# A change to a kernel

A Trainium2 kernel in raw Bass. Each change is traced through the code before it is run; then its result is given, and at the end why.

## The kernel

This version passes the check below. Parts that the changes do not touch are left out, as marked.

~~~python
from contextlib import ExitStack
import concourse.bass as bass
from concourse import mybir
F32 = mybir.dt.float32
F32R = mybir.dt.float32r
ALU = mybir.AluOpType
ACT = mybir.ActivationFunctionType
AX = mybir.AxisListType
P = 128
C = 4
T = 512
NT = T // P
BANKS = 8
NEG = -1.0e30
EPS = 1e-5
DEPTH_A, DH_A, LOC, BUCKET = 4, 16, 4, 64
NB_A = T // BUCKET
HID_A = 4 * P
HEADS_R, D_R, QG = 16, 8, 8
GROUPS = T // QG
TILES = C * GROUPS
# ... lines 22 to 30 stand in the diff
DEPTH_W, HEADS_W, D_W, WIN = 2, 8, 64, 64
PAIRS = HEADS_W // 2
HID_W, HT_W = 341, 3
TAPS, DFT = 256, 384
FT = DFT // P
def columns(parts):
    at, out = 0, {}
    for name, width in parts:
        out[name] = (at, width)
        at += width
    return out, at
CONST, CONST_W = columns([
    ("ident", 128), ("mean", 128), ("ones", 128), ("pair_ones", 128), ("own_query", 128), ("fold", 128),
# ... lines 44 to 50 left out
WE, WE_W = columns([("experts", EXPERTS * P), ("gate", EXPERTS), ("be", P), ("bg", EXPERTS)])
WR, WR_W = columns([("q", 128), ("k", 128), ("v", 128), ("o", 128), ("bq", 1), ("bk", 1), ("bv", 1), ("bo", 1)])
# ... lines 53 to 58 left out
SLOT = max(WA_W, WE_W, WR_W, WW_W, WH_W)
LOADS = ["A0", "A1", "A2", "A3", "E", "R0", "E", "R1", "W0", "W1", "H", "W0", "W1"]
class Step:
    def __init__(self, kind, n, k, load, stream, norm, updated, shift, affine, rotations, c=0, w=0, i=0, half=0, which=0, conv=0,
                 x="", pt=0, hp=0, src="", via="", dst="", gain=None, table=None, name="", u=0, tile=None):
        self.kind, self.n, self.k = kind, n, k
        self.load, self.stream, self.norm, self.shift = load, stream, norm, shift
# ... lines 66 to 68 left out
        self.half, self.which, self.conv = half, which, conv
        self.x, self.pt, self.hp = x, pt, hp
        self.src, self.via, self.dst = src, via, dst
# ... lines 72 to 110 left out
def make_plan():
    plan, seen, released = [], {}, []
    banks, before, newest = [], [], [-1] * BANKS
    state = {"tile": 0, "stream": 0, "load": -1, "pool": range(BANKS)}
    lane_norm, lane_shift, lane_stream = [-1] * C, [-1] * C, [0] * C
    def add(kind, load=None, **more):
        n = seen.get(kind, 0)
        seen[kind] = n + 1
        lane = more.get("c", 0)
# ... lines 120 to 123 left out
        step = Step(kind, n, state["tile"], load=state["load"] if load is None else load, stream=state["stream"],
                    norm=lane_norm[lane], updated=tuple(lane_stream),
                    shift=lane_shift[lane], affine=seen.get("affine", 0),
# ... lines 127 to 143 left out
    def weights():
# ... lines 145 to 210 left out
        norm(src="outer", via="stream", dst="normed", gain=None, table=None)
# ... lines 212 to 222 left out
        norm(src="outer", via="stream", dst="normed", gain=None, table=None)
# ... lines 224 to 228 left out
    def stage_w():
# ... lines 230 to 235 left out
        for layer in range(DEPTH_W):
# ... lines 237 to 239 left out
            slot, newest_in = [], {}
# ... lines 241 to 265 left out
            for j in range(len(units) + 4):
                c, at = divmod(j, lane_units)
# ... lines 268 to 278 left out
                if 2 <= j <= len(units) + 1:
                    lane, i, hp = units[j - 2]
                    add("w_turn", c=lane, i=i, hp=hp)
                if 3 <= j <= len(units) + 2:
                    lane, i, hp = units[j - 3]
# ... lines 284 to 321 left out
        norm(src="outer", via="stream", dst="normed", gain=None, table=None)
# ... lines 323 to 335 left out
    norm(src="outer", via="stream", dst="inner", gain=None, table=None)
# ... lines 337 to 341 left out
    norm(src="outer", via="stream", dst="inner", gain=None, table=None)
    stage_w()
    stage_h()
    norm(src="outer", via="stream", dst="inner", gain=None, table=None)
# ... lines 346 to 351 left out
        self.which, self.G, self.g = which, G, G % BATCH
        self.at = which * TILES + G
        self.batch = G // BATCH
        self.lane, self.block = divmod(self.batch, NT)
        self.group = BATCH * self.block + self.g
        self.nk = NT if which else self.block + 1
        self.slot = G // QG % 3
        self.cols = slice(QG * (G % QG), QG * (G % QG + 1))
# ... lines 360 to 362 left out
def hybrid_network(nc, ins, scratch, out):
    plan, released, bank_of, tile_before = make_plan()
    ctx = ExitStack()
    with ctx:
        def sb(name, shape, dtype=F32):
            return ctx.enter_context(nc.sbuf_tensor(name, shape, dtype))
        sems = {}
        def sem(name):
            if name not in sems:
                sems[name] = ctx.enter_context(nc.semaphore(name))
            return sems[name]
        bank = [ctx.enter_context(nc.psum_tensor(f"bank{b}", [P, T], F32)) for b in range(BANKS)]
# ... lines 375 to 382 left out
        slots = [sb(f"slot{s}", [P, SLOT]) for s in range(2)]
# ... lines 384 to 394 left out
        def carve(*shape):
            size = 1
            for s in shape:
                size *= s
            a = place[0][:, cursor[0]:cursor[0] + size]
            cursor[0] += size
            assert cursor[0] <= place[1], cursor[0]
            if len(shape) == 1:
                return a
            names = "abcd"[:len(shape)]
            return a.rearrange(f"p ({' '.join(names)}) -> p {' '.join(names)}",
                               **{n: s for n, s in zip(names[1:], shape[1:])})
# ... lines 407 to 413 left out
        TA = carve(2, 2, T)
# ... lines 415 to 427 left out
        rank = carve(16, 8)
        GS = carve(16, 8)
        GST = carve(C * T)
        ACC = carve(2, NT, P)
        cursor[0] = 0
# ... lines 433 to 439 stand in the diff
        cursor[0], place = 0, [halves, WORK_W - LOW]
        A4, AX4 = carve(2, 2, T), carve(2, 2, T)
        B4 = carve(2, T)
        EK_HI, EK_LO = carve(ET_W), carve(ET_W)
        place = [work, WORK_W]
        position_heads = shifted
        key_table = work[:, LOW + 2048:LOW + 2048 + ET_W]
        ET8 = work[0:D_R, LOW + 2048 + ET_W:LOW + 2048 + ET_W + 2 * T]
# ... lines 448 to 453 stand in the diff
        VW = carve(2, NT, T)
        R1, RS, R2 = carve(3, T), carve(3, T), carve(3, T)
        SW, PW = carve(2, 2, 256), carve(3, 2, 256)
        TW = carve(2, T)
        AW = carve(PAIRS, T)
# ... lines 459 to 475 left out
        def k_(name):
            a, w = CONST[name]
            return const[:, a:a + w]
        ident = k_("ident")
        eps_col = k_("eps")
        def wt(step, table_, name, lo=0, width=None):
            a, w = table_[name]
            s = slots[step.load % 2]
            return s[:, a + lo:a + lo + (w if width is None else width)]
        def bc(ap, shape):
            return ap.broadcast_to(shape)
# ... lines 487 to 491 left out
        def tile_of(k):
            return bank[bank_of[k]]
        block = ctx.enter_context(nc.Block())
        def source_ready(eng, s, c):
            if s.via == "shift":
                eng.wait_ge(sem("shift_done"), C * s.shift + c + 1)
            elif s.via == "norm":
                eng.wait_ge(sem("norm_done"), C * (s.norm - (s.kind == "norm_mean")) + c + 1)
            else:
                eng.wait_ge(sem("stream_done"), s.updated[c])
        def reached(eng, name, count):
# ... lines 503 to 511 stand in the diff
                yield T_, st
        def batch_after(T_, lag):
            k, rest = divmod(T_ - lag, BATCH)
            return k if rest == 0 and 0 <= k < BATCHES else None
        def folds_before(which, T_):
            return sum(lag + BATCH * k < T_ for lag in FOLDS[which] for k in range(BATCHES))
        def weights_here(eng, s):
            eng.wait_ge(sem(f"slot{s.load % 2}_loaded"), 16 * (s.load // 2 + 1))
        @block.sync
        def _(sp):
            stage_ends = {}
            for s in plan:
                if s.load >= 0 and s.kind not in ("weights", "tables"):
                    stage_ends[s.load] = s.stream + (s.kind in ("fold", "a_mlp", "expert_out", "r_out", "w_mlp", "h_out"))
            def tables(s):
                if s.which < 2:
                    w = s.which
                    if w == 1:
                        sp.wait_ge(sem("r_head_copied"), BATCHES)
# ... lines 531 to 533 left out
                    sp.dma_start(ET8[0:D_R, lo:lo + rows], ins["embk"][w]).then_inc(sem("embk_loaded"), 16)
# ... lines 535 to 537 left out
                    sp.dma_start(padded[0:first, :], bc(embv[0:1, :], [first, D_R])).then_inc(sem("embv_padded"), 16)
                    sp.dma_start(padded[first:first + rows, :], embv).then_inc(sem("embv_padded"), 16)
                    last = 2 * T - 1 - first - rows
                    sp.dma_start(padded[first + rows:2 * T - 1, :], bc(embv[rows - 1:rows, :], [last, D_R]))\
                        .then_inc(sem("embv_padded"), 16)
                    sp.wait_ge(sem("embk_widened"), 2 * w + 2)
                    for j in range(2 * QG):
                        shift = QG - 1 - j % QG
                        sp.dma_start(key_table[D_R * j:D_R * j + D_R, :], ET8[0:D_R, shift:shift + ET_W])\
                            .then_inc(sem("key_table"), 16)
                    sp.wait_ge(sem("embv_padded"), 48 * (w + 1))
                    sp.dma_start(value_table, bass.AP(padded.tensor, EV_LO * D_R, [[D_R, P], [1, EV_W * D_R]]))\
                        .then_inc(sem("value_table"), 16)
                    sp.dma_start(far_before, bass.AP(padded.tensor, 0, [[0, P], [1, QG * D_R]]))\
                        .then_inc(sem("value_table"), 16)
                    sp.dma_start(far_after, bass.AP(padded.tensor, (2 * T - 1 - QG) * D_R, [[0, P], [1, QG * D_R]]))\
                        .then_inc(sem("value_table"), 16)
                else:
                    sp.wait_ge(sem("r_head_copied"), 2 * BATCHES)
                    sp.dma_start(table[:, 6144:8192], ins["rotary"]).then_inc(sem("rotary_loaded"), 16)
                    sp.dma_start(table[:, 0:6144], ins["dft"]).then_inc(sem("dft_loaded"), 16)
            def weights(s):
                if s.load >= 2:
                    sp.wait_ge(sem("stream_done"), stage_ends[s.load - 2])
                src = ins["w" + s.name]
                sp.dma_start(slots[s.load % 2][:, 0:src.shape[1]], src).then_inc(sem(f"slot{s.load % 2}_loaded"), 16)
            def w_rotate(s):
                sp.wait_ge(sem("w_sin"), s.n + 1)
                step = D_W // 2
                for a in range(0, P, step):
                    to = a ^ step
                    sp.dma_start(R2[to:to + step, s.n % 3, :], RS[a:a + step, s.n % 3, :]).then_inc(sem(f"w_swapped{s.n % 3}"), 16)
# ... lines 570 to 588 left out
        def _(pe):
# ... lines 590 to 594 left out
            def mm(o, l, r, start=True, stop=True):
                return pe.matmul(o, l, r, start=start, stop=stop)
# ... lines 597 to 608 left out
            def norm_mean(s):
                source_ready(pe, s, s.c)
                mm(take(s.k)[:, :], k_("mean"), streams[s.src][:, s.c, :]).then_inc(tile_full, 1)
            def norm_scale(s):
                pe.wait_ge(sem("norm_squared"), s.n + 1)
                mm(take(s.k)[:, :], k_("mean"), squared[:, s.c, :]).then_inc(tile_full, 1)
# ... lines 615 to 625 left out
            def a_context(s):
# ... lines 627 to 634 left out
                for u in range(1, NB_A):
                    dst = o[0:64, (u - 1) * 65:u * 65]
# ... lines 637 to 694 left out
            def gate(s):
                o = take(s.k)
                for c in range(C):
                    pe.wait_ge(sem("norm_done"), C * s.norm + c + 1)
                    for a in range(NT):
                        dst = o[:, (c * NT + a) * 8:(c * NT + a + 1) * 8]
                        mm(dst, normed[:, c, a * P:(a + 1) * P], wt(s, WE, "gate"), stop=False)
                        last = mm(dst, k_("ones")[0:1, :], wt(s, WE, "bg")[0:1, :], start=False)
                last.then_inc(tile_full, 1)
            def gate_turn(s):
                pe.wait_ge(sem("gate_done"), s.n + 1)
                for c in range(C):
                    o = take(s.k + c)
                    for a in range(NT):
                        last = pe.transpose(o[0:8, a * P:(a + 1) * P], GS[:, c * NT + a, :], ident)
# ... lines 710 to 715 left out
            def expert_out(s):
# ... lines 717 to 720 left out
                for a in range(NT):
                    last = mm(o[:, a * P:(a + 1) * P], ACC[:, s.c % 2, a, :], ident, start=False, stop=(a == NT - 1))
# ... lines 723 to 732 left out
            def core(s):
                for k in s.tile:
                    name, count = released[k]
                    pe.wait_ge(sem(name), count)
                pe.wait_ge(sem("r_q_copied"), C * (s.which + 1))
                pe.wait_ge(sem("r_keys_split"), C * (s.which + 1))
                pe.wait_ge(sem("r_values_copied"), C * (s.which + 1))
# ... lines 740 to 745 stand in the diff
                    if t.g % 4 == 0:
                        Q = t.at // 4
# ... lines 748 to 754 stand in the diff
                            last = mm(bank[6][:, :], exact_("repeat")[:, to:to + P], rows_[:, half, Q % 2, :],
                                      start=(half == 0), stop=(half == 1))
                        last.then_inc(sem("r_repeated"), 1)
                def scores(t):
                    Q, o = t.at // 4, bank[t.G % 2]
                    reached(pe, "r_exp", t.at - 1)
                    mine = slice((t.g % 4) * P, (t.g % 4 + 1) * P)
                    for half, keys_ in ((0, KR_HI), (0, KR_LO), (1, KR_HI)):
                        mm(o[:, 0:t.nk * P], A4[:, half, Q % 2, mine], keys_[:, t.lane, 0:t.nk * P],
                           start=(half == 0 and keys_ is KR_HI), stop=False)
                    pe.wait_ge(sem("r_diagonal"), Q + 1)
                    at_table = (T - QG) - t.group * QG
                    for half in range(2):
                        last = mm(o[:, 0:t.nk * P], B4[:, Q % 2, mine], two_tables[half][:, at_table:at_table + t.nk * P],
                                  start=False, stop=(half == 1 and s.which == 1))
                    if s.which == 0:
                        last = mm(o[:, (t.nk - 1) * P:t.nk * P], exact_("causal_query"),
                                  exact_("causal_rows")[:, P - QG - QG * t.g:2 * P - QG - QG * t.g], start=False)
# ... lines 773 to 789 stand in the diff
                        elif apart > 1:
                            rows_ = far_after
# ... lines 792 to 800 stand in the diff
                    if not (0 <= k < BATCHES and part < QG):
                        return
                    lane, block = divmod(k, NT)
                    nk = NT if s.which else block + 1
                    two = sorted((2 * k % 3, (2 * k + 1) % 3))
                    moving = PT[:, two[0]:two[1] + 1:two[1] - two[0]]
                    steps = [(b, i) for b in range(nk) for i in range(4)]
                    if part == 0:
                        pe.wait_ge(sem("r_values_spread"), 4 * (C * s.which + lane) + 4)
                        reached(pe, "r_head_copied", BATCHES * s.which + k)
                    for b, i in steps[-(-part * len(steps) // QG):-(-(part + 1) * len(steps) // QG)]:
                        for strip in range(4):
                            last = mm(bank[7][32 * strip:32 * strip + 32, 0:P], VS[:, b, strip, i, :], moving[:, :, b, 4 * strip + i, :],
                                      start=((b, i) == steps[0]), stop=((b, i) == steps[-1]))
                        if (b, i) == steps[-1]:
                            last.then_inc(sem("r_values"), 1)
                def fold(T_):
                    for half, lag in enumerate(FOLDS[s.which]):
                        k = batch_after(T_, lag)
                        if k is None:
                            continue
                        pe.wait_ge(sem("r_chosen"), base + BATCH * k + QG * (half + 1))
                        if s.which == 0:
                            at_half = halves_of(k)[half]
                            for i in range(4):
                                for strip in range(4):
                                    last = mm(bank[7][32 * strip:32 * strip + 32, at_half:at_half + 64],
# ... lines 828 to 851 stand in the diff
                if s.which:
                    last = mm(o, wt(s, WR, "o"), position_heads[:, s.c, :], start=False)
                last.then_inc(tile_full, 1)
            def w_rotate(s):
                pe.wait_ge(sem("shift_done"), C * s.shift + s.c + 1)
                mm(take(s.k)[:, :], wt(s, WW, s.x, s.pt * P, P), shifted[:, s.c, :]).then_inc(tile_full, 1)
            def w_length(s):
                pe.wait_ge(sem("w_squared"), s.n + 1)
                mm(take(s.k)[:, :], k_("pair_ones"), SQW[:, s.which, :]).then_inc(tile_full, 1)
            def w_value(s):
                mm(take(s.k)[:, :], shifted[:, s.c, s.i * P:(s.i + 1) * P], wt(s, WW, "v")).then_inc(tile_full, 1)
            def w_scores(s):
                pe.wait_ge(sem("w_scaled"), 8 * (s.n // 16) + 2 * s.hp + 2)
                lo = 0 if s.i else WIN
                for a in range(2):
                    rows_ = slice(D_W * a, D_W * a + D_W)
                    mm(take(s.k + a)[:, WIN + lo:256], QW[rows_, s.hp, s.i * P:(s.i + 1) * P],
                       KW[rows_, s.hp, s.i * P - WIN + lo:(s.i + 1) * P]).then_inc(tile_full, 1)
            def w_turn(s):
                pe.wait_ge(sem("w_weighed"), s.n + 1)
                o = take(s.k)
                for a in range(2):
                    for blk in range(0 if s.i else 1, 2):
                        last = pe.transpose(o[:, (2 * a + blk) * P:(2 * a + blk + 1) * P],
                                            PW[:, s.n % 3, a, blk * P:(blk + 1) * P], ident)
# ... lines 877 to 939 left out
            def h_forward(s):
# ... lines 941 to 959 left out
            parts = dict(weights=lambda s: weights_here(pe, s), enter=enter, leave=leave, norm_mean=norm_mean, norm_scale=norm_scale, a_project=a_project, a_context=a_context,
                         a_scores=a_scores, a_turn=a_turn, a_values=a_values, a_out=a_out, a_mlp=a_mlp, gate=gate, gate_turn=gate_turn,
                         expert=expert, expert_out=expert_out, r_project=r_project, core=core, r_out=r_out,
                         w_rotate=w_rotate, w_length=w_length, w_value=w_value, w_scores=w_scores, w_turn=w_turn,
# ... lines 964 to 970 left out
        def _(act):
# ... lines 972 to 979 left out
            def norm_scale(s):
                variance = full(s.k)[:, :]
                act.activation(variance, variance, ACT.Ln, bias=eps_col[:, 0:1]).then_inc(sem("norm_log"), 1)
                act.wait_ge(sem("norm_log"), s.n + 1)
                act.activation(squared[:, s.c, :], variance, ACT.Exp, scale=-0.5).then_inc(sem("norm_rstd"), 1)
            def a_project(s):
# ... lines 986 to 993 left out
                act.activation(EE[:, :, :], EB[:, :, :], ACT.Exp).then_inc(sem("a_linear_exp"), 1)
            def a_context(s):
                copy(QT[0:64, :], full(s.k)[0:64, :]).then_inc(sem("a_q_turned"), 1)
            def a_scores(s):
                i, lo = s.i % 2, (0 if s.w else P)
                for h in range(LOC):
                    act.wait_ge(sem("a_scored"), LOC * s.n + h + 1)
                    last = act.activation(PA[:, i, h, lo:256], SA[:, i, h, lo:256], ACT.Exp, scale=-1.0,
                                          bias=small_a[:, s.i % 4, h:h + 1], accum_out=small_a[:, 4 + s.i % 4, h:h + 1])
                last.then_inc(sem("a_exp"), 1)
            def a_turn(s):
                i = s.i % 2
                src, dst = full(s.k), TA[:, i, 0, :]
                if s.w:
                    copy(dst, src[:, :]).then_inc(sem("a_turned_act"), 1)
                else:
                    copy(dst.rearrange("p (a b t) -> p a b t", a=2, b=2)[:, :, 1, :],
                         src[:, :].rearrange("p (a b t) -> p a b t", a=2, b=2)[:, :, 1, :]).then_inc(sem("a_turned_act"), 1)
            def a_out(s):
                copy(AT, full(s.k)[:, :]).then_inc(sem("a_heads"), 1)
            def a_mlp(s):
                for j in range(4):
                    act.activation(HB[:, s.c, j, :], full(s.k + j)[:, :], ACT.Gelu, bias=wt(s, WA, "b1", j, 1))\
                        .then_inc(sem("a_gelu"), 1)
                act.preload_act_table_set("natural_log_exp_and_others")
            def gate(s):
                act.wait_ge(sem("gate_shifted"), s.n + 1)
                act.activation(GE, GL, ACT.Exp).then_inc(sem("gate_exp"), 1)
# ... lines 1022 to 1024 left out
            def r_project(s):
                act.wait_ge(tile_full, s.k + 2)
                keys_ = KR_HI[:, s.c, :]
                if s.which == 0:
                    act.activation(keys_, tile_of(s.k + 1)[:, :], ACT.Identity, scale=float(D_R) ** -0.5)\
                        .then_inc(sem("r_keys_copied"), 1)
                else:
                    act.activation(keys_, tile_of(s.k + 1)[:, :], ACT.Identity, bias=wt(s, WR, "bk"))\
# ... lines 1033 to 1035 left out
            def core(s):
                def turned(t):
                    act.wait_ge(sem("r_turned"), t.at + 1)
                    m = t.G // QG
                    if t.G % QG == 0 and m >= 3:
                        act.wait_ge(sem("r_values"), BATCHES * s.which + (m - 3) // 2 + 1)
                    copy(PT[:, t.slot, 0:t.nk, :, t.cols].rearrange("p b h q -> p b q h"),
                         bank[2 + t.G % 2][:, 0:t.nk * P].rearrange("p (b q h) -> p b q h", b=t.nk, q=QG))\
                        .then_inc(sem("r_turn_copied"), 1)
# ... lines 1045 to 1055 stand in the diff
                full(s.k)
                act.activation(SQW[:, s.which, :], tile_of(s.k)[:, :], ACT.Square).then_inc(sem("w_squared"), 1)
            def w_length(s):
                act.wait_ge(tile_full, s.k + 1)
                act.activation(tile_of(s.k)[:, :], tile_of(s.k)[:, :], ACT.Ln, bias=eps_col[:, 1:2], scale=2.0 ** 30)\
                    .then_inc(sem("w_log"), 1)
                act.wait_ge(sem("w_log"), s.n + 1)
                reached(act, "w_scaled", s.n - s.i + 1)
                act.activation(RNW[:, s.which, :], tile_of(s.k)[:, :], ACT.Exp, bias=eps_col[:, 2:3], scale=-0.5)\
# ... lines 1065 to 1067 left out
            def w_scores(s):
                lo = 64 if s.i else P
                for a in range(2):
                    act.wait_ge(sem("w_scored"), 2 * s.n + a + 1)
                    last = act.activation(PW[:, s.n % 3, a, lo:256], SW[:, s.n % 2, a, lo:256], ACT.Exp, scale=-1.0,
                                          bias=small_w[:, s.n % 4, a:a + 1], accum_out=small_w[:, s.n % 4, 2 + a:3 + a])
# ... lines 1074 to 1086 left out
            def w_mlp(s):
                for j in range(HT_W):
                    act.activation(GW[:, s.n % 2, j, :], full(s.k + 2 * j)[:, :], ACT.Gelu, bias=wt(s, WW, "b1g", j, 1))\
# ... lines 1090 to 1097 left out
            def h_project(s):
                act.activation(KH[:, s.c, :], full(s.k)[:, :], ACT.Identity, bias=wt(s, WH, "bk")).then_inc(sem("h_projected"), 1)
                act.activation(VH[:, s.c, :], full(s.k + 1)[:, :], ACT.Identity, bias=wt(s, WH, "bv")).then_inc(sem("h_projected"), 1)
                act.activation(QH[:, s.c, :], full(s.k + 2)[:, :], ACT.Identity, bias=wt(s, WH, "bq")).then_inc(sem("h_projected"), 1)
            def h_turn(s):
                copy(KTH[:, s.n % 2, :, :].rearrange("p a t -> p (a t)"), full(s.k)[:, :]).then_inc(sem("h_turned"), 1)
            def h_forward(s):
                for part in range(2):
                    copy(XH[:, s.n % 2, part, :], full(s.k + part)[:, 0:DFT]).then_inc(sem("h_transformed"), 1)
            parts = dict(weights=lambda s: weights_here(act, s), norm_mean=norm_mean, norm_scale=norm_scale, a_project=a_project, a_context=a_context, a_scores=a_scores, a_turn=a_turn,
# ... lines 1108 to 1116 left out
        def _(dve):
# ... lines 1118 to 1125 left out
            def tables(s):
# ... lines 1127 to 1132 left out
                dve.tensor_copy(ET8[:, 0:lo], bc(ET8[:, lo:lo + 1], [D_R, lo])).then_inc(sem("embk_widened"), 1)
# ... lines 1134 to 1141 left out
            def add_residual(s, k, stream, bias=None):
                o = full(k)[:, :]
                if bias is None:
                    step = dve.tensor_tensor(stream[:, s.c, :], o, stream[:, s.c, :], ALU.add)
                else:
                    step = dve.scalar_tensor_tensor(out=stream[:, s.c, :], in0=o, scalar=bias, in1=stream[:, s.c, :],
                                                    op0=ALU.add, op1=ALU.add)
                step.then_inc(sem("stream_done"), 1)
            def fold(s):
# ... lines 1151 to 1157 left out
            def norm_scale(s):
                dst = streams[s.dst][:, s.c, :]
# ... lines 1160 to 1164 left out
                else:
                    dve.tensor_tensor(dst, centered[:, s.c, :], squared[:, s.c, :], ALU.mult).then_inc(sem("norm_done"), 1)
# ... lines 1167 to 1228 left out
            def gate(s):
                v = "p (t e) -> p t e"
                wide = [P, 16, EXPERTS]
                dve.tensor_copy(GG, full(s.k)[:, 0:P].rearrange(v, t=16)).then_inc(sem("gate_copied"), 1)
                dve.wait_ge(sem("gate_copied"), s.n + 1)
                link(dve.tensor_reduce(out=gmax, in_=GG, axis=AX.X, op=ALU.max))
                dve.tensor_tensor(GL, GG, bc(gmax.unsqueeze(2), wide), ALU.subtract).then_inc(sem("gate_shifted"), 1)
                dve.memset(GST, 0.0)
                dve.wait_ge(sem("gate_exp"), s.n + 1)
                link(dve.tensor_reduce(out=gsum, in_=GE, axis=AX.X, op=ALU.add))
                link(dve.reciprocal(gsum, gsum))
                link(dve.tensor_tensor(GG, GE, bc(gsum.unsqueeze(2), wide), ALU.mult))
                square = [P, 16, EXPERTS, EXPERTS]
                other, own = bc(GG.unsqueeze(2), square), bc(GG.unsqueeze(3), square)
                v4 = "p t (e o) -> p t e o"
                dve.tensor_tensor(CMP.rearrange(v4, e=8), other, own, ALU.is_gt)
                link(dve.tensor_tensor(CEQ.rearrange(v4, e=8), other, own, ALU.is_equal))
                link(dve.tensor_tensor(CEQ, CEQ, bc(k_("lower").unsqueeze(1), [P, 16, 64]), ALU.mult))
                link(dve.tensor_tensor(CMP, CMP, CEQ, ALU.add))
                link(dve.tensor_reduce(out=rank, in_=CMP.rearrange(v4, e=8), axis=AX.X, op=ALU.add))
                link(dve.scalar_tensor_tensor(out=GL, in0=rank, scalar=2.0, in1=GG, op0=ALU.is_lt, op1=ALU.mult))
                link(dve.tensor_reduce(out=gsum2, in_=GL, axis=AX.X, op=ALU.add))
                link(dve.reciprocal(gsum2, gsum2))
                dve.tensor_tensor(GS, GL, bc(gsum2.unsqueeze(2), wide), ALU.mult).then_inc(sem("gate_done"), 1)
            def expert(s):
                if s.half == 0 and s.c == 0:
                    dve.wait_ge(sem("gate_done"), s.n // (2 * C) + 1)
                for e in range(EXPERTS):
                    for a in range(2):
# ... lines 1258 to 1261 left out
                        if e == 0:
                            step = dve.tensor_scalar(acc, o, share, None, ALU.mult)
                        else:
                            dve.wait_ge(sem("expert_scaled"), 16 * s.n + 2 * (e - 1) + a + 1)
                            step = dve.scalar_tensor_tensor(out=acc, in0=o, scalar=share, in1=acc, op0=ALU.mult, op1=ALU.add)
                        step.then_inc(sem("expert_scaled"), 1)
            def expert_out(s):
                add_residual(s, s.k, outer)
            def r_project(s):
# ... lines 1271 to 1273 left out
                if s.c == 0:
                    dve.wait_ge(sem("key_table"), 16 * 2 * QG * (s.which + 1))
                    dve.tensor_copy(EK_HI, key_table).then_inc(sem("r_key_halves"), 1)
                    dve.wait_ge(sem("r_key_halves"), 2 * s.which + 1)
                    dve.tensor_tensor(EK_LO, key_table, whole_words(EK_HI), ALU.subtract).then_inc(sem("r_key_halves"), 1)
# ... lines 1279 to 1282 left out
                else:
                    link(dve.tensor_scalar(whole, o, wt(s, WR, "bq"), float(D_R) ** -0.5, ALU.add, ALU.mult))
                link(dve.tensor_copy(QR_HI[:, s.c, :].bitcast(F32R), whole))
                dve.tensor_tensor(QR_LO[:, s.c, :], whole, QR_HI[:, s.c, :], ALU.subtract).then_inc(sem("r_q_copied"), 1)
                dve.wait_ge(sem("r_keys_copied"), C * s.which + s.c + 1)
                scalar, op = (float(D_R) ** -0.5, ALU.mult) if s.which == 0 else (wt(s, WR, "bk"), ALU.add)
                dve.scalar_tensor_tensor(out=KR_LO[:, s.c, :], in0=tile_of(s.k + 1)[:, :], scalar=scalar,
                                         in1=whole_words(KR_HI[:, s.c, :]), op0=op, op1=ALU.subtract).then_inc(sem("r_keys_split"), 1)
# ... lines 1291 to 1297 stand in the diff
                def chosen(t):
                    half = t.G // QG % 2
                    dve.wait_ge(sem("r_embedded"), t.at + 1)
                    if t.G % QG == 0:
                        reached(dve, "r_folded", 2 * BATCHES * s.which + 2 * (t.batch - 1) + half + 1 if t.batch else 0)
                    dve.tensor_tensor(WB[:, half, :, t.cols], bank[4 + t.G % 2][:, 0:P].rearrange("p (h q) -> p h q", h=HEADS_R),
                                      k_("own_query").rearrange("p (h q) -> p h q", h=HEADS_R), ALU.mult)\
                        .then_inc(sem("r_chosen"), 1)
                def diagonal(t):
                    if t.g % 4 == 0:
                        Q = t.at // 4
                        dve.wait_ge(sem("r_repeated"), Q + 1)
                        dve.tensor_tensor(B4[:, Q % 2, :].rearrange("p (a f) -> p a f", a=4),
                                          bank[6][:, :].rearrange("p (a f) -> p a f", a=4),
                                          bc(k_("diag_query").unsqueeze(1), [P, 4, P]), ALU.mult)\
                            .then_inc(sem("r_diagonal"), 1)
                def maxima(t):
                    dve.wait_ge(sem("r_scores"), t.at + 1)
                    dve.tensor_reduce(out=NBR[:, t.G % 4:t.G % 4 + 1], in_=bank[t.G % 2][:, 0:score_columns(t)], axis=AX.X, op=ALU.max,
# ... lines 1317 to 1330 stand in the diff
                        return
                    dve.wait_ge(sem("r_values"), BATCHES * s.which + k + 1)
                    if s.which == 0:
                        dve.wait_ge(sem("r_folded"), 2 * k + 2)
                    lane, block = divmod(k, NT)
                    places = [(0, 0, P)] if halves_of(k)[0] == 0 else [(0, 64, 64), (64, 0, 64)]
                    for to, src, n in places:
                        dst, o = centered[:, lane, block * P + to:block * P + to + n], bank[7][:, src:src + n]
                        if s.which == 0:
                            last = dve.tensor_copy(dst, o)
                        else:
# ... lines 1342 to 1353 stand in the diff
                t = 0 if s.x == "q" else 2
                if s.n == 0:
                    dve.wait_ge(sem("rotary_loaded"), 16)
                reached(dve, "w_scaled", s.n - 2)
                dve.wait_ge(sem("w_squared"), s.n + 1)
# ... lines 1359 to 1367 left out
            def w_scores(s):
                lo = 64 if s.i else P
                for a in range(2):
                    dve.tensor_tensor_reduce(out=SW[:, s.n % 2, a, lo:256], in0=full(s.k + a)[:, lo:256],
                                             in1=k_("window_mask")[:, lo - 64:192], scale=-8.0, scalar=3e38,
# ... lines 1373 to 1384 left out
            def w_weigh(s):
# ... lines 1386 to 1389 left out
                for a in range(2):
                    row = PW[:, s.n % 3, a, lo:256]
                    last = dve.tensor_scalar(row, row, inverse[:, a:a + 1], None, ALU.mult)
# ... lines 1393 to 1402 left out
            def h_forward(s):
# ... lines 1404 to 1420 left out
            parts = dict(weights=lambda s: weights_here(dve, s), tables=tables, enter=enter, leave=leave, norm_mean=norm_mean, norm_scale=norm_scale, fold=fold, a_project=a_project,
                         a_linear=a_linear, a_context=a_context, a_scores=a_scores, a_turn=a_turn, a_values=a_values,
                         a_out=a_out, a_mlp=a_mlp, gate=gate, expert=expert, expert_out=expert_out, r_project=r_project,
                         core=core, r_out=r_out, w_rotate=w_rotate, w_scale=w_scale, w_scores=w_scores, w_turn=w_turn,
                         w_weigh=w_weigh, w_out=w_out, w_mlp=w_mlp, h_forward=h_forward, h_inverse=h_inverse, h_out=h_out)
            dve.wait_ge(sem("const_loaded"), 16)
            for s in plan:
                if s.kind in parts:
                    parts[s.kind](s)
        @block.gpsimd
        def _(pool):
            half = P // 2
            def norm_scale(s):
                if s.gain:
# ... lines 1435 to 1438 left out
                    a = streams[s.dst][:, s.c, :]
                    pool.tensor_scalar(a, a, wt(s, s.table, s.gain[1]), None, ALU.add).then_inc(sem("norm_done"), 1)
                    pool.wait_ge(sem("norm_done"), C * s.norm + s.c + 1)
            def shift(s):
                reached(pool, "w_added", s.rotations)
# ... lines 1444 to 1447 left out
                if s.c == 0 and s.via == "norm":
                    for lane in range(C):
                        source_ready(pool, s, lane)
                    stage = s.n // (2 * DEPTH_W * C)
                    pool.memset(PW[:, :, :, 0:WIN], 0.0).then_inc(sem("pad_cleared"), 1)
                    pool.wait_ge(sem("pad_cleared"), stage + 1)
# ... lines 1454 to 1459 stand in the diff
                pool.memset(VS, 0.0).then_inc(sem("r_values_cleared"), 1)
                pool.wait_ge(sem("r_values_cleared"), s.which + 1)
                def spread(t):
                    Q, half, first = t.at // 4, t.g % 2, t.group - t.g % 4
                    queries = (QR_HI, QR_LO)[half]
                    if t.g % 4 == 2 and t.G >= 8:
                        pool.wait_ge(sem("r_scores"), t.at - t.G % 4 - 4)
                    if t.g % 4 >= 2:
                        one_lane = queries[:, t.lane, first * QG:(first + 4) * QG]
                        pool.tensor_tensor(A4[:, half, Q % 2, :].rearrange("p (t h) -> p t h", h=HEADS_R),
                                           bc(one_lane.unsqueeze(2), [P, 4 * QG, HEADS_R]),
                                           bc(k_("spread_mask").unsqueeze(1), [P, 4 * QG, HEADS_R]), ALU.mult)\
                            .then_inc(sem("r_spread" if s.which == 0 else "r_keys_spread"), 1)
                    elif s.which:
                        if Q >= CHUNKS + 2:
                            pool.wait_ge(sem("r_repeated"), Q - 1)
                        by_token = queries[:, :, first * QG:(first + 4) * QG].rearrange("p l t -> p t l")
                        mask = k_("swap_mask")[:, HEADS_R * t.lane:HEADS_R * (t.lane + 1)].rearrange("p (l m) -> p l m", l=C)
                        wide = [P, 4 * QG, C, HEADS_R // C]
                        pool.tensor_tensor(AX4[:, half, Q % 2, :].rearrange("p (t l m) -> p t l m", t=4 * QG, l=C),
                                           bc(by_token.unsqueeze(3), wide), bc(mask.unsqueeze(1), wide), ALU.mult)\
                            .then_inc(sem("r_spread"), 1)
                def lane_values(T_):
                    lane, rest = divmod(T_ - (BATCH + 2), NT * BATCH)
                    if T_ == 0:
                        lane, rest = 0, 0
                    elif rest or not 1 <= lane < C:
                        return
# ... lines 1488 to 1499 stand in the diff
                pool.tensor_tensor(R1[:, s.n % 3, :], R1[:, s.n % 3, :], R2[:, s.n % 3, :], ALU.add).then_inc(sem("w_added"), 1)
            def h_forward(s):
                b = s.n % 2
# ... lines 1503 to 1509 stand in the diff
                    parts[s.kind](s)
def shape_constants():
    import numpy as np
    p = np.arange(P)
    const = np.zeros((P, CONST_W), np.float32)
    def put(name, a):
        at, w = CONST[name]
        const[:a.shape[0], at:at + w] = a
    put("ident", np.eye(P))
# ... lines 1519 to 1521 left out
    put("own_query", QG - 1 - p[:, None] % 64 // D_R == p[None, :] % QG)
    put("fold", (p[None, :] // 32 == p[None, :] % 32 // D_R) & (p[:, None] % D_R == p[None, :] % D_R))
    put("spread_mask", p[:, None] // D_R == np.arange(HEADS_R)[None, :])
    x = np.arange(192)[None, :]
    put("repeat", (p[:, None] % D_R == x % D_R) & (x // 64 == 1))
    put("diag_query", p[:, None] % 64 // D_R == p[None, :] // HEADS_R)
    put("causal_query", p[:, None] == p[None, :] // HEADS_R)
    x = np.arange(2 * P - QG)[None, :]
    put("causal_rows", np.where((x - (P - QG) > p[:, None]) & (p[:, None] < QG), NEG, 0.0))
    lane_head = np.arange(C)[:, None] + 4 * (np.arange(HEADS_R)[None, :] % 4)
    put("swap_mask", p[:, None] // D_R == lane_head.reshape(1, -1))
# ... lines 1533 to 1551 left out
    turn = np.arange(T)[:, None] * theta[None, :]
# ... lines 1553 to 1557 left out
def lay_out(inputs):
    import numpy as np
    arrays = {}
    def pack(name, names, width, parts):
        a = np.zeros((P, width), np.float32)
        for key, value in parts.items():
            at, w = names[key]
# ... lines 1565 to 1631 left out
~~~

## The check

Each version is built for the chip and then run in the instruction-level simulator with its race detector on. The run must end, and the outputs must be finite and agree with the reference within bounds. A version can fail by a data race, a semaphore race, a deadlock, NaN or inf, wrong values, a read of memory that it has not written, or a refusal by the build. The simulator fills memory that was never written with NaN and refuses most reads of bytes that still belong to an earlier tile.

## Change 1, to the kernel above

~~~diff
--- before.py
+++ after.py
@@ -22,9 +22,10 @@
 CHUNKS = TILES // 4
 BATCH = 16
 BATCHES = TILES // BATCH
-SCORES, NORMAL, TURN, EMBED, CHOSEN = 6, 7, 8, 9, 10
+SCORES, TURN, EMBED, CHOSEN = 6, 8, 10, 12
 FOLDS, VALUES = ((24, 26), (18, 26)), 24
 STEPS = TILES + BATCH + 2
+assert STEPS % 2 == 0
 ET_W = 2 * T - QG
 EV_LO, EV_W = 2 * P, 3 * P
 EXPERTS = 8
@@ -433,7 +434,7 @@
         place = [low, LOW]
         QR_HI, QR_LO = squared, inner
         VR = normed[:, :, :].rearrange("p c (a f) -> p c a f", a=NT)
-        PR = carve(3, T)
+        PR3 = carve(3, T)
         NBR, RSR, RIR = carve(4), carve(8), carve(8)
         VS = carve(NT, 4, 4, 32)
         PT = carve(3, NT, HEADS_R, QG * QG)
@@ -448,6 +449,7 @@
         value_table = table_low[:, 0:EV_W * D_R]
         far_before, far_after = table_low[:, EV_W * D_R:EV_W * D_R + 64], table_low[:, EV_W * D_R + 64:EV_W * D_R + 128]
         KR_HI, KR_LO = (table_keys[:, a * C * T:(a + 1) * C * T].rearrange("p (c t) -> p c t", c=C) for a in range(2))
+        PR = [PR3[:, 0], PR3[:, 1], PR3[:, 2], slots[1][:, WR_W + 2048:WR_W + 2048 + T]]
         WB = slots[1][:, WR_W:WR_W + 2 * HEADS_R * QG * QG].rearrange("p (a h q) -> p a h q", a=2, h=HEADS_R)
         cursor[0] = 0
         QW, KW = carve(PAIRS, T), carve(PAIRS, T)
@@ -503,9 +505,9 @@
             if not isinstance(count, int) or count > 0:
                 eng.wait_ge(sem(name), count)
         def score_columns(t):
-            return t.nk * P if t.which or t.g < 3 else (t.nk - 1) * P + (t.g + 1) * QG
+            return t.nk * P if t.which or t.g < 4 else (t.nk - 1) * P + (t.g + 1) * QG
         def core_steps(which):
-            for T_ in range(STEPS):
+            for T_ in range(0, STEPS, 2):
                 def st(work_, lag, T_=T_):
                     if 0 <= T_ - lag < TILES:
                         work_(Tile(which, T_ - lag))
@@ -740,6 +742,7 @@
                 pe.wait_ge(sem("r_key_halves"), 2 * (s.which + 1))
                 pe.wait_ge(sem("r_constants"), 1)
                 pe.wait_ge(sem("value_table"), 48 * (s.which + 1))
+                pe.wait_ge(sem("value_table_relative"), 1)
                 two_tables = (EK_HI, EK_LO)
                 base = s.which * TILES
                 def spread(t):
@@ -748,7 +751,7 @@
                         pe.wait_ge(sem("r_spread"), 2 * Q + 2)
                         if s.which:
                             pe.wait_ge(sem("r_keys_spread"), 2 * (Q - CHUNKS) + 2)
-                            reached(pe, "r_position_copied", folds_before(1, t.G + SCORES - 1))
+                            reached(pe, "r_position_copied", 4 * folds_before(1, t.G + SCORES - 2))
                         rows_ = A4 if s.which == 0 else AX4
                         for half in range(2):
                             to = QG * D_R * (1 - half)
@@ -773,17 +776,19 @@
                     last.then_inc(sem("r_scores"), 1)
                 def turn(t):
                     pe.wait_ge(sem("r_normal"), t.at + 1)
+                    reached(pe, "r_turn_copied", t.at - 1)
                     o = bank[2 + t.G % 2]
                     for b in range(t.nk):
-                        last = pe.transpose(o[:, b * P:(b + 1) * P], PR[:, t.G % 3, b * P:(b + 1) * P], ident)
+                        last = pe.transpose(o[:, b * P:(b + 1) * P], PR[t.G % 4][:, b * P:(b + 1) * P], ident)
                     last.then_inc(sem("r_turned"), 1)
                 def embedded(t):
                     pe.wait_ge(sem("r_turn_copied"), t.at + 1)
                     reached(pe, "r_chosen", t.at - 1)
                     o = bank[4 + t.G % 2]
-                    for b in range(max(t.nk, 2)):
+                    near = list(range(t.nk)) if s.which else [t.block - 1, t.block]
+                    for j, b in enumerate(near):
                         apart = b - t.block
-                        if b >= t.nk:
+                        if b < 0:
                             rows_ = k_("zeros")
                         elif apart < -1:
                             rows_ = far_before
@@ -792,9 +797,8 @@
                         else:
                             first = (P * (apart + 1) + P - QG - QG * t.g) * D_R
                             rows_ = value_table[:, first:first + QG * D_R]
-                        strip = slice(64 * (b % 2), 64 * (b % 2) + 64)
-                        last = mm(o[strip, 0:P], rows_, PT[:, t.slot, min(b, t.nk - 1), :, t.cols],
-                                  start=(b < 2), stop=(b + 2 >= max(t.nk, 2)))
+                        strip = slice(64 * (j % 2), 64 * (j % 2) + 64)
+                        last = mm(o[strip, 0:P], rows_, PT[:, t.slot, max(b, 0), :, t.cols], start=(j < 2), stop=(j + 2 >= len(near)))
                     last.then_inc(sem("r_embedded"), 1)
                 def values(T_):
                     k, part = divmod(T_ - VALUES, BATCH)
@@ -828,24 +832,27 @@
                                               k_("fold")[:, 32 * i:32 * i + 32], WB[:, half, 4 * strip + i, :],
                                               start=False, stop=False)
                         else:
-                            pe.wait_ge(sem("r_diagonal"), min(CHUNKS * 2, CHUNKS + (T_ - SCORES) // 4 + 1))
-                            reached(pe, "r_position_copied", folds_before(s.which, T_))
-                            rows_ = slice(32 * (k // NT), 32 * (k // NT) + 32)
-                            for to in range(C):
-                                for i in range(4):
-                                    last = mm(bank[6][rows_, 64 * to:64 * to + 64], k_("fold")[:, 32 * i:32 * i + 32],
+                            pe.wait_ge(sem("r_diagonal"), min(CHUNKS * 2, CHUNKS + (T_ - 4) // 4 + 1))
+                            reached(pe, "r_position_copied", 4 * folds_before(s.which, T_))
+                            for i in range(4):
+                                for to in range(C):
+                                    last = mm(bank[6][32 * to:32 * to + 32, 0:64], k_("fold")[:, 32 * i:32 * i + 32],
                                               WB[:, half, C * i + to, :], start=(i == 0), stop=(i == 3))
                         last.then_inc(sem("r_folded"), 1)
                 for T_, st in core_steps(s.which):
                     st(scores, SCORES)
-                    st(spread, SCORES - 1)
+                    st(scores, SCORES - 1)
+                    st(spread, SCORES - 2)
                     st(turn, TURN)
+                    st(turn, TURN - 1)
                     st(embedded, EMBED)
+                    st(embedded, EMBED - 1)
                     values(T_)
+                    values(T_ + 1)
                     fold(T_)
                 pe.wait_ge(sem("r_head_copied"), BATCHES * (s.which + 1))
                 if s.which:
-                    pe.wait_ge(sem("r_position_copied"), 2 * BATCHES)
+                    pe.wait_ge(sem("r_position_copied"), 2 * C * BATCHES)
             def r_out(s):
                 o = take(s.k)[:, :]
                 last = mm(o, wt(s, WR, "o"), centered[:, s.c, :], stop=not s.which)
@@ -1045,11 +1052,13 @@
                 def exps(t):
                     act.wait_ge(sem("r_max"), t.at + 1)
                     n = score_columns(t)
-                    act.activation(PR[:, t.G % 3, 0:n], bank[t.G % 2][:, 0:n], ACT.Exp, bias=NBR[:, t.G % 4:t.G % 4 + 1],
+                    act.activation(PR[t.G % 4][:, 0:n], bank[t.G % 2][:, 0:n], ACT.Exp, bias=NBR[:, t.G % 4:t.G % 4 + 1],
                                    accum_out=RSR[:, t.G % 8:t.G % 8 + 1]).then_inc(sem("r_exp"), 1)
                 for T_, st in core_steps(s.which):
                     st(exps, SCORES)
+                    st(exps, SCORES - 1)
                     st(turned, TURN)
+                    st(turned, TURN - 1)
             def w_rotate(s):
                 if s.c == 0 and s.pt == 0 and s.x == "q":
                     act.wait_ge(sem("norm_done"), C * (s.norm + 1))
@@ -1291,7 +1300,7 @@
             def core(s):
                 def normal(t):
                     inverse = RIR[:, t.G % 8:t.G % 8 + 1]
-                    row = PR[:, t.G % 3, 0:score_columns(t)]
+                    row = PR[t.G % 4][:, 0:score_columns(t)]
                     dve.wait_ge(sem("r_exp"), t.at + 1)
                     link(dve.reciprocal(inverse, RSR[:, t.G % 8:t.G % 8 + 1]))
                     dve.tensor_scalar(row, row, inverse, None, ALU.mult).then_inc(sem("r_normal"), 1)
@@ -1317,14 +1326,15 @@
                                       negate=True).then_inc(sem("r_max"), 1)
                 def position_copy(T_):
                     for half, lag in enumerate(FOLDS[s.which]):
-                        k = batch_after(T_, lag + 1)
+                        k = batch_after(T_, lag + 2)
                         if s.which == 0 or k is None:
                             continue
                         dve.wait_ge(sem("r_folded"), 2 * BATCHES + folds_before(s.which, T_))
                         lane, block = divmod(k, NT)
-                        rows_, to = slice(32 * lane, 32 * lane + 32), block * P + 64 * half
-                        dve.tensor_copy(position_heads[rows_, :, to:to + 64],
-                                        bank[6][rows_, 0:256].rearrange("p (l q) -> p l q", l=C)).then_inc(sem("r_position_copied"), 1)
+                        to = block * P + 64 * half
+                        for one in range(C):
+                            dve.tensor_copy(position_heads[32 * lane:32 * lane + 32, one, to:to + 64],
+                                            bank[6][32 * one:32 * one + 32, 0:64]).then_inc(sem("r_position_copied"), 1)
                 def head_copy(T_):
                     k = batch_after(T_, VALUES + QG)
                     if k is None:
@@ -1342,12 +1352,15 @@
                             last = dve.tensor_scalar(dst, o, wt(s, WR, "bv"), None, ALU.add)
                     last.then_inc(sem("r_head_copied"), 1)
                 for T_, st in core_steps(s.which):
-                    st(normal, NORMAL)
                     st(chosen, CHOSEN)
+                    st(chosen, CHOSEN - 1)
                     position_copy(T_)
                     head_copy(T_)
-                    st(diagonal, SCORES - 1)
                     st(maxima, SCORES)
+                    st(maxima, SCORES - 1)
+                    st(normal, SCORES)
+                    st(diagonal, SCORES - 2)
+                    st(normal, SCORES - 1)
             def r_out(s):
                 add_residual(s, s.k, outer, wt(s, WR, "bo") if s.which else None)
             def w_rotate(s):
@@ -1454,6 +1467,12 @@
                 pool.tensor_copy(shifted[0:half, s.c, :], inner[0:half, s.c, :])
                 pool.tensor_copy(shifted[half:P, s.c, 1:T], inner[half:P, s.c, 0:T - 1]).then_inc(sem("shift_done"), 1)
                 pool.wait_ge(sem("shift_done"), s.n + 1)
+            def gate(s):
+                if s.n == 0:
+                    pool.wait_ge(sem("value_table"), 48)
+                    rows_ = value_table.rearrange("p (x d) -> p x d", d=D_R)
+                    pool.tensor_tensor(rows_, rows_, bc(far_before[:, 0:D_R].unsqueeze(1), [P, EV_W, D_R]), ALU.subtract)\
+                        .then_inc(sem("value_table_relative"), 1)
             def core(s):
                 pool.wait_ge(sem("r_q_copied"), C * (s.which + 1))
                 pool.wait_ge(sem("r_values_copied"), C * (s.which + 1))
@@ -1488,12 +1507,17 @@
                     if lane:
                         pool.wait_ge(sem("r_values"), BATCHES * s.which + NT * lane)
                     for i in range(4):
-                        pool.tensor_copy(VS[:, :, :, i, D_R * i:D_R * i + D_R].rearrange("p b s d -> p (b s) d"),
-                                         VR[:, lane].rearrange("p b (s x) -> p (b s) x", s=4)[:, :, D_R * i:D_R * i + D_R])\
-                            .then_inc(sem("r_values_spread"), 1)
+                        dst = VS[:, :, :, i, D_R * i:D_R * i + D_R].rearrange("p b s d -> p (b s) d")
+                        src = VR[:, lane].rearrange("p b (s x) -> p (b s) x", s=4)[:, :, D_R * i:D_R * i + D_R]
+                        if s.which:
+                            step = pool.tensor_copy(dst, src)
+                        else:
+                            step = pool.tensor_tensor(dst, src, bc(far_before[:, 0:D_R].unsqueeze(1), [P, 4 * NT, D_R]), ALU.add)
+                        step.then_inc(sem("r_values_spread"), 1)
                 for T_, st in core_steps(s.which):
                     lane_values(T_)
                     st(spread, 0)
+                    st(spread, -1)
             def w_rotate(s):
                 pool.wait_ge(sem("w_cos"), s.n + 1)
                 pool.wait_ge(sem(f"w_swapped{s.n % 3}"), 64 * (s.n // 3 + 1))
@@ -1503,7 +1527,7 @@
                 pool.wait_ge(sem("h_multiplied"), s.n + 1)
                 pool.tensor_tensor(YH[:, b, 0, :], M1[:, b, 0, :], M2[:, b, 1, :], ALU.subtract).then_inc(sem("h_product"), 1)
                 pool.tensor_tensor(YH[:, b, 1, :], M1[:, b, 1, :], M2[:, b, 0, :], ALU.add).then_inc(sem("h_product"), 1)
-            parts = dict(weights=lambda s: weights_here(pool, s), norm_scale=norm_scale, shift=shift, core=core, w_rotate=w_rotate, h_forward=h_forward)
+            parts = dict(weights=lambda s: weights_here(pool, s), norm_scale=norm_scale, shift=shift, gate=gate, core=core, w_rotate=w_rotate, h_forward=h_forward)
             pool.wait_ge(sem("const_loaded"), 16)
             for s in plan:
                 if s.kind in parts:
~~~

### Trace

1. The diff, hunk by hunk.
 - Lags become SCORES 6, TURN 8, EMBED 10, CHOSEN 12; NORMAL goes; STEPS must be even.
 - PR becomes four row buffers: three in `PR3`, the fourth in `slots[1]` behind WB.
 - `score_columns` is full for g < 4; `core_steps` moves by 2.
 - PE: new wait on `value_table_relative`; position counts times 4; `turn` waits on `r_turn_copied`; `embedded` takes only two blocks when which is 0; `fold` for which 1 writes four quadrants of bank 6; each work item runs for two tiles.
 - ACT and DVE: paired items, `normal` beside `maxima`, four position copies per fold.
 - Pool: a new `gate` part subtracts `far_before` from `value_table`; `lane_values` adds it to V when which is 0; `spread` is paired.

2. Trip counts. TILES = 4·64 = 256, BATCHES = 16, STEPS = 274, even. Steps are 0, 2, ..., 272. Folds fall on 24, 26 or 18, 26 plus 16k, position copies on lag+2, head copies on 32+16k (last 272), lane changes on 18+64·lane. All are even, so `rest == 0` still hits each. `values(T_)` and `values(T_ + 1)` cover both parities; the last part is at 271, inside step 270.

3. Fourth PR buffer. WR_W = 516 and WB takes 2048, so it spans 2564 to 3076. Does it fit SLOT? Most WW widths are left out. From use, q, k, v and o appear 512 wide each and the MLP needs 682 or more plus 384, above 3100; the printed lines show no overflow. R0 and R1 are loads 5 and 7, both in slot 1, and an R load would write only the first 516 columns. Load 9 waits for `stage_ends[7]`.

4. Reuse of PR[t%4]. `exps(t)` waits on `r_max`, hence on `scores(t)`. For t = 4, scores are at step 10 and `turn(0)` at step 8; for t = 5, scores are at step 10 and `turn(1)` at step 8. Both turns precede on PE, where matmuls complete in program order as the TensorE page of the Trainium skill states. The overwrite is ordered.

5. Stale columns in PR. `turn` transposes all nk·128 columns while `exps` may write fewer. Tiles g = 0..3 of each batch write every column of buffers 0..3, with masked entries exp'd to 0. Tile g = 4 writes (nk-1)·128+40 columns and leaves zeros behind. With four buffers the bound 4 is the needed one.

6. Deadlock in a middle step T. PE runs scores T-6, T-5, spread T-4, turns T-8, T-7, embedded T-10, T-9. DVE begins with chosen T-12, T-11, whose embeddings were at PE step T-2. Then come maxima T-6, T-5, normal T-6, diagonal T-4, normal T-5. ACT runs exps T-6, T-5 and then turned T-8, T-7. `scores(T-5)` needs exp T-7 from ACT step T-2. `turn(T-8)` needs copy T-10 from ACT step T-2. `embedded(T-9)` needs chosen T-11, at the head of DVE step T. No cycle appears. At T = 6, the maxima of tiles 0 and 1 precede both normals, as exps need.

7. PSUM banks. `scores` on bank t%2 waits for exp t-2; `turn` on 2+t%2 now waits for copy t-2, `t.at - 1` being exactly that count; `embedded` waits for chosen t-2. NBR slot t%4 is reused by maxima(t) after normal(t-4) waited for its exp.

8. Bank 6. Spread of chunk Q is at step 4Q+4, after scores of chunk Q-1 waited for its diagonal. Folds for which 1 are at 18, 26, ..., always 2 mod 4. At T = 18 the wait is 64+14//4+1 = 68, chunks 0 to 3, and chunk 3 was spread at step 16. At T = 26 it is 70, chunk 5 at step 24. At 266 the min gives 128. Next spread, step 20 (tile 16): `4 * folds_before(1, 20)` = 4, supplied by DVE `position_copy(20)`, which precedes maxima and waits only for the fold of step 18. The final 2·4·16 = 128 matches.

9. Fold data. For each `to`, output is partitions 32·to to +32, columns 0:64, start at i = 0. Zero regions are per bank and quadrant, so starts in four quadrants do not disturb each other. Before, column group `to` went to `position_heads[lane rows, to]`; now quadrant `one` goes there. Is a copy from quadrant `one` to quadrant `lane` legal? The Trainium skill's VectorE page treats input and output start quadrants separately, and there is one input, so the two-SBUF-input hazard cannot apply.

10. WB and PT. Fold half 1 at lag 26 needs chosen up to T-11, done at the head of DVE step T. Values of batch k begin at 24+16k after `embedded(T-9)` waited for the copy of tile 16k+15, so the last PT tile is in. Tile 24 overwrites PT slot 0 at ACT step 32 and waits for batch 0, finished by PE step 30. Tile 16 rewrites WB half 0 at step 28, after the fold at 24.

11. Pool. `spread` now covers T and T+1. At step 82 `lane_values` waits for four `r_values`, met in PE step 78, which needs no tile above 79. Values of batch 4 start at 88. Chunk order and the A4 guard on `r_scores` keep their meaning, since tiles still go in order.

12. Relative embedding. Rows are normalised, so Σp(v+far)+Σp(e-far) equals Σp(v+e), and blocks with apart < -1 contribute zero. In block 0, b = -1 uses `zeros` with the written PT block 0. Shapes: `value_table` [P,384,8] against a broadcast [P,384,8]; VS [P,16,8] against [P,16,8]. All are SBUF, legal on Pool. Which 1 reloads the table after all 16 head copies, so it sees raw values and keeps its far rows.

13. Could Pool's `gate` hang? It waits for 48 on `value_table`, fed by SP after DVE `tables`. The plan position of the which-0 tables step is left out, so this stays unverified; nothing printed makes that step depend on Pool passing the gate. PE waits for `value_table_relative` before the core, which orders the rewrite before `embedded`.

14. Weighing. No fault is found. The riskiest new access is the fourth PR buffer with its partly written rows, closed by `t.g < 4` and by PE order of turn before scores. The remaining doubt is the hidden place of the tables step and SLOT. The forecast is that it should pass.

Verdict before the run: it passes the check (chance of passing: 82 in 100).

### Result

The version passed the check. It also gave the right result on a Trainium2 chip.

## Why change 1 passed

A near version failed with a data race:

~~~text
PsumBankConflict: PSUM bank conflict (core 0): PE WRITE(bank2) and the earlier Activation READ(bank2) both use PSUM bank 2, partitions 0-31, and nothing orders them: the earlier instruction is Activation instruction #662 and engine PE is only synchronized with Activation instructions through #661.
Prior Instruction I-23809 : ACT Activation wait:S[r_turned]>=1 out=[dt.float32@low_set+3604:[[15912, 128], [1, 8], [64, 16]]] in=[dt.float32@bank2_set:[[512, 128], [1, 128]], 0, 1, 0] func=ActivationFunctionType.Identity  update:S[r_turn_copied]++1
[cut]
~~~

From that version to this one:

~~~diff
--- before.py
+++ after.py
@@ -777,4 +777,5 @@
                 def turn(t):
                     pe.wait_ge(sem("r_normal"), t.at + 1)
+                    reached(pe, "r_turn_copied", t.at - 1)
                     o = bank[2 + t.G % 2]
                     for b in range(t.nk):
~~~

The easiest place to break was the reuse of banks 2 and 3 in `turn`, which writes `bank[2 + t.G % 2]`. Before the change, `turn(t)` ran at step t+8. `embedded(t-2)` had run one step earlier and waited for `r_turn_copied` ≥ `t.at - 1`, which ordered ACT's copy of tile t-2 before the new transpose.

With paired steps, `turn(2)` and `embedded(0)` both fall in step 10, and `turn` is issued first. The needed wait would come too late. The added `reached(pe, "r_turn_copied", t.at - 1)` restores it: tile 2 waits for count 1, the copy of tile 0. Tile 3 waits for 2 on bank 3.

The near version lacks only that line. Its message names a PE write of bank2 against ACT's read waiting on `r_turned` ≥ 1, which is tile 0's copy. The PE write is likely `turn(2)`. PE was synchronized only through ACT #661, likely `exps(3)`, on which `scores(5)` waits; ACT runs it just before `turned(0)`, #662.

The wait cannot deadlock: copies 0 and 1 belong to ACT step 8. The deciding rule is in the message, and the Trainium skill's PSUM page states it too: two engines must be ordered on one bank and quadrant. That page makes the conflict a hardware error; the near version on a chip is not run.

The trace in hindsight. The forecast was right. Step 7 decided it: `turn` "now waits for copy t-2, `t.at - 1` being exactly that count"; step 6 showed that this copy comes from ACT step T-2, so no cycle forms. Step 7 did not say why the old order had needed no such wait, and step 14 ranked the fourth PR buffer above this bank reuse.

Step 1 is false in "each work item runs for two tiles": on PE, `st(spread, SCORES - 2)` and `fold(T_)` are single, as is `diagonal` on DVE.

Step 3's SLOT bound was a guess from use, and step 13's `tables` position rested on left-out lines. The pass settles both for this build, and also the cross-quadrant copy left as a question in step 9.

To carry over. When a software pipeline is regrouped to run two tiles per step, check for each reused PSUM bank whether the wait that protected its rewrite, perhaps one inside a later stage, is still issued before that rewrite.
